# A change to a kernel

A Trainium2 kernel in raw Bass. Each change is traced through the code before it is run; then its result is given, and at the end why.

## The inputs

The reference program's inputs, by name, type and shape:

~~~text
x: float32 [32, 256, 384]
adj: float32 [32, 256, 256]
L0_gnn_Wl: float32 [2, 384, 384]
L0_gnn_bl: float32 [2, 384]
L0_gnn_Ws: float32 [2, 384, 384]
L0_gnn_bs: float32 [2, 384]
L0_gnn_Wr: float32 [2, 384, 384]
L0_gnn_br: float32 [2, 384]
L0_gnn_ln_w: float32 [2, 384]
L0_gnn_ln_b: float32 [2, 384]
L1_gnn_Wq: float32 [384, 384]
L1_gnn_bq: float32 [384]
L1_gnn_Wk: float32 [384, 384]
L1_gnn_bk: float32 [384]
L1_gnn_Wv: float32 [384, 384]
L1_gnn_bv: float32 [384]
L1_gnn_beta: float32 []
~~~

## The kernel

This version passes the check below.

~~~python
from contextlib import ExitStack
import numpy as np
import concourse.bass as bass
from concourse import mybir
F32 = mybir.dt.float32
F32R = mybir.dt.float32r
BF16 = mybir.dt.bfloat16
F16 = mybir.dt.float16
ALU = mybir.AluOpType
ACT = mybir.ActivationFunctionType
AX = mybir.AxisListType
P = 128
NH = 12
VP = 3
SLOTS = 3
EPS_GRAPH = 1e-12
EPS_NORM = 1e-5
EPS_ATTN = 1e-10
MASKED = -9000000000000000.0
BIG = 3.0e38
PARTS = ((0, 0), (0, 1), (1, 0))
HEADS = (0, 4, 8, 9, 1, 5, 2, 6, 10, 11, 3, 7)
ORDER = {
    "pe": """
        turn_y.0-1 attend.5-1 weights.7-1 turn_y.1-1 scores.9-1 a_mix.0-1 attend.6-1 scores.10-1 attend.7-1
        turn_y.2-1 weights.8-1 a_mix.1-1 q.0 weights.9-1 scores.11-1 q.1 q.2 attend.8-1 k.0 weights.10-1 k.1
        turn_h.0 attend.9-1 k.2 weights.11-1 turn_h.1 attend.10-1 v.0 turn_h.2 v.1 attend.11-1 b_scores.0
        b_proj.0 turn_x.0 b_proj.1 turn_x.1 b_proj.2 b_proj.3 b_turn.0 turn_x.2 scores.0 b_proj.4 scores.1
        b_proj.5 weights.0 scores.2 a_scores.0 scores.3 weights.1 b_mix.0 scores.4 attend.0 attend.1 weights.2
        b_mix.1 a_proj.0 scores.5 weights.3 attend.2 a_turn.0 a_proj.1 a_proj.2 attend.3 weights.4 scores.6
        a_proj.3 scores.7 weights.5 a_proj.4 weights.6 attend.4 a_proj.5 scores.8""",
    "act": """
        turn_y.0-1 scores.8-1 weights.7-1 turn_y.1-1 scores.9-1 turn_y.2-1 weights.8-1 scores.10-1 q.0
        weights.9-1 q.1 h_norm.0 q.2 scores.11-1 k.0 weights.10-1 turn_h.0 k.1 k.2 turn_h.1 weights.11-1
        turn_h.2 v.0 v.1 b_proj.0 turn_x.0 b_scores.0 b_proj.1 turn_x.1 b_proj.2 c_norm.0 turn_x.2 b_proj.3
        b_turn.0 scores.0 c_store.0 scores.1 b_proj.4 b_proj.5 weights.0 scores.2 weights.1 scores.3 weights.2
        scores.4 a_scores.0 b_norm.0 a_proj.0 a_turn.0 weights.3 b_apply.0 a_proj.1 scores.5 weights.4
        scores.6 a_proj.2 a_proj.3 weights.5 a_proj.4 b_norm2.0 weights.6 scores.7 a_proj.5""",
    "dve": """
        scores.8-1 turn_y.0-1 a_proj.5-1 attend.5-1 scores.9-1 weights.7-1 turn_y.1-1 a_mix.0-1 scores.10-1
        turn_y.2-1 attend.7-1 weights.8-1 a_mix.1-1 h_norm.0 q.0 scores.11-1 weights.9-1 q.1 q.2 h_apply.0 k.0
        weights.10-1 attend.9-1 turn_h.0 k.1 k.2 turn_h.1 weights.11-1 turn_h.2 attend.11-1 c_sum.0 v.0 v.1
        b_scores.0 c_stat.0 b_proj.0 turn_x.0 b_proj.1 c_stat.1 turn_x.1 b_mask.0 c_norm.0 scores.0 c_apply.0
        b_turn.0 scores.1 turn_x.2 scores.2 b_proj.4 weights.0 b_proj.5 a_scores.0 scores.3 weights.1 b_mix.0
        attend.1 scores.4 weights.2 b_mix.1 b_norm.0 a_mask.0 b_apply.0 a_proj.0 weights.3 a_turn.0 scores.5
        a_proj.1 attend.3 scores.6 weights.4 b_resid.0 b_resid.1 weights.5 b_norm2.0 scores.7 a_proj.4 b_out.0
        weights.6""",
    "pool": """
        q.0 c_sum.0 v.0 v.1 b_turn.0 q.2 b_apply.0 a_turn.0""",
}
SPLITS = {
    "act": """
        a_scores.0 a_scores.0 a_scores.0 a_scores.0 a_scores.0 a_scores.0 a_scores.0 a_scores.0 a_scores.0
        a_proj.1 a_proj.1 a_proj.2 a_proj.2 a_proj.3 a_proj.3 a_proj.4 a_proj.4 a_proj.5
        b_proj.0 b_proj.1 b_proj.2 b_proj.3 b_proj.4 b_proj.5 a_proj.1 a_proj.2 a_proj.3""",
    "dve": """
        a_mask.0 a_mask.0 a_mask.0 a_mask.0 a_mask.0 a_mask.0 a_mask.0 a_mask.0 a_mask.0
        a_proj.1 a_proj.1 a_proj.1 a_proj.1 a_proj.4 a_proj.4 a_proj.4 a_proj.4 a_proj.5
        b_turn.0 b_turn.0 b_proj.4 b_proj.5 b_proj.5 a_mask.0 a_proj.1 a_proj.4 a_proj.4""",
}
STAGE_D = ("c_sum", "c_stat", "c_norm", "c_apply", "c_store")
STAGE_C = ("q", "k", "v", "scores", "weights", "attend")
def schedule(engine, t, batches):
    steps = []
    for word in ORDER[engine].split():
        step, _, late = word.partition("-")
        name, k = step.split(".")
        if name in STAGE_D:
            stage = 3
        elif name in STAGE_C:
            stage = 2
        else:
            stage = 0 if name.startswith("a_") or name == "turn_x" else 1
        at = t - int(late or 0)
        if 0 <= at - stage < batches:
            steps.append((name, int(k), at))
    return steps
def graph_attention_kernel(nc, x, adj, wl, ws, wr, bl, bs, br, ln_w, ln_b,
                           wq, wk, wv, bq, bk, bv, beta, out):
    NB, S, D = x.shape
    NT = S // P
    NC = D // P
    HD = D // NH
    HPG = P // HD
    LAYERS = wl.shape[0]
    TEMPER = float(D) ** -0.5
    SCALE = float(HD) ** -0.5
    assert NT == 2 and NC == 3 and LAYERS == 2 and HD == 32
    x_v = x.rearrange("b (i p) d -> b p i d", p=P)
    adj_v = adj.rearrange("b (i p) j -> b p i j", p=P)
    out_v = out.rearrange("b (i p) d -> b p i d", p=P)
    with ExitStack() as ctx:
        def sb(name, shape, dt=F32):
            return ctx.enter_context(nc.sbuf_tensor(name, shape, dt))
        def bank(name):
            return ctx.enter_context(nc.psum_tensor(name, [P, 512], F32))
        def sem(name):
            return ctx.enter_context(nc.semaphore(name))
        w_graph = [[sb(f"w_graph{l}{p}", [P, NC, 3, D], F32R) for p in "hl"] for l in range(LAYERS)]
        w_qkv = [sb(f"w_qkv{p}", [P, NC, 3, D], F32R) for p in "hl"]
        bias_rows = sb("bias_rows", [P, 3, D], F32R)
        pick_bias = [sb(f"pick_bias{l}", [P, P], F32R) for l in range(LAYERS)]
        ident = sb("ident", [P, P])
        q_bias = sb("q_bias", [P, NC])
        k_bias = sb("k_bias", [P, NC])
        v_bias = sb("v_bias", [P, D])
        g1_col = sb("g1_col", [P, NC])
        b1_col = sb("b1_col", [P, NC])
        g2_row = sb("g2_row", [P, D])
        b2_row = sb("b2_row", [P, D])
        beta_col = sb("beta_col", [P, 1])
        x_in = sb("x_in", [P, NT, D])
        adj_in = sb("adj_in", [P, NT, S])
        hT_ac = [sb(f"hT_ac{p}", [P, NC, S], F32R) for p in "hl"]
        hT_b = [sb(f"hT_b{p}", [P, NC, S], F32R) for p in "hl"]
        expu = sb("expu", [P, NT, S])
        attT = [sb(f"attT{p}", [P, NT, S], F32R) for p in "hl"]
        up = [sb(f"up{p}", [P, NT, P], F32R) for p in "hl"]
        low = [sb(f"low{p}", [P, NT, P], F32R) for p in "hl"]
        hlr = [sb(f"hlr{p}", [P, NT, 2, D], F32R) for p in "hl"]
        self_part = sb("self_part", [P, NT, D])
        mixed = sb("mixed", [P, NT, D])
        normed = sb("normed", [P, NT, D])
        diag_tmp = sb("diag_tmp", [P, NT, P], BF16)
        y_in = sb("y_in", [P, NT, D])
        res = sb("res", [P, NT, D])
        bias_adj = sb("bias_adj", [P, NT, S])
        qk_hi = sb("qk_hi", [P, 2, NC, S], F32R)
        qk_lo = sb("qk_lo", [P, 2, NC, S], F32R)
        q_st = sb("q_st", [P, NH, S], F32R)
        k_st = sb("k_st", [P, NH, S], F32R)
        v_parts = sb("v_parts", [P, NT, NH, VP, HD], BF16)
        v_rest = sb("v_rest", [P, NT, D])
        neg_adj = v_rest[:, :, 0:S]
        masked = sb("masked", [P, NT, S])
        prob = sb("prob", [P, 2, NT, S])
        pT_hi = sb("pT_hi", [P, 2, NT, S], F16)
        pT_lo = sb("pT_lo", [P, 2, NT, S], F16)
        result = sb("result", [P, NT, D])
        att = result[:, :, :].rearrange("p i (h d) -> p i h d", h=NH)
        negmax = sb("negmax", [P, NT])
        ubias = sb("ubias", [P, NT])
        zsum = sb("zsum", [P, NT])
        ssum = sb("ssum", [P, NT])
        diag = sb("diag", [P, NT])
        inv_s = {k: sb(f"inv_s_{k}", [P, NT]) for k in "ab"}
        hmin = sb("hmin", [P, NT, NH])
        hsum = sb("hsum", [P, NT, NH])
        hinv = sb("hinv", [P, NT, NH])
        norms = ("a", "b", "y", "c")
        stats = {k: sb(f"stats_{k}", [P, NT, 6]) for k in norms}
        mv = {k: sb(f"mv_{k}", [P, NT, 2]) for k in norms}
        var = {k: sb(f"var_{k}", [P, NT]) for k in "ab"}
        var.update({k: mv[k][:, :, 1] for k in "yc"})
        eps = {"a": EPS_GRAPH, "b": EPS_GRAPH, "y": EPS_NORM, "c": EPS_NORM}
        shift = sb("shift", [P, NT])
        inv_s2 = {k: sb(f"inv_s2_{k}", [P, NT]) for k in "ab"}
        eps_col = {EPS_GRAPH: sb("eps_graph", [P, 1]), EPS_NORM: sb("eps_norm", [P, 1])}
        lnv = {k: sb(f"lnv_{k}", [P, NT]) for k in norms}
        y0 = {k: sb(f"y0_{k}", [P, NT]) for k in norms}
        tmp = {k: sb(f"tmp_{k}", [P, NT]) for k in norms}
        rstd = {k: sb(f"rstd_{k}", [P, NT]) for k in norms}
        def flat(ap):
            return ap.rearrange("p i j -> p (i j)")[:, 0:D]
        staging = [flat(prob[:, 0, :, :]), flat(prob[:, 1, :, :]), flat(bias_adj[:, :, :])]
        staging += [y_in[:, i, :] for i in range(NT)] + [flat(masked[:, :, :])]
        staging += [buf[:, i, :] for buf in (res, result, v_rest) for i in range(NT)]
        BATCH = 3 * NC
        bank_w = [bank("bank_w0"), bank("bank_w1")]
        bank_u = bank("bank_u")
        bank_t = bank("bank_t")
        bank_m = bank("bank_m")
        bank_s = bank("bank_s")
        bank_p = bank("bank_p")
        bank_o = bank("bank_o")
        s_setup = sem("s_setup")
        s_const = sem("s_const")
        s_stage = [sem(f"s_stage{n}") for n in range(3)]
        s_w_hi, s_split = sem("s_w_hi"), sem("s_split")
        s_pool_c = sem("s_pool_c")
        s_xa, s_xb = sem("s_xa"), sem("s_xb")
        s_adj = {k: sem(f"s_adj_{k}") for k in "abc"}
        s_tx_pe, s_tx_hi, s_tx_lo = sem("s_tx_pe"), sem("s_tx_hi"), sem("s_tx_lo")
        s_th_pe, s_th_f, s_th_lo = sem("s_th_pe"), sem("s_th_f"), sem("s_th_lo")
        s_ty_pe, s_ty_hi, s_ty_lo = sem("s_ty_pe"), sem("s_ty_hi"), sem("s_ty_lo")
        s_u, s_ub, s_exp, s_em = sem("s_u"), sem("s_ub"), sem("s_exp"), sem("s_em")
        s_proj, s_proj_hi, s_proj_rd = sem("s_proj"), sem("s_proj_hi"), sem("s_proj_rd")
        s_at, s_at_hi, s_at_lo, s_cut = sem("s_at"), sem("s_at_hi"), sem("s_at_lo"), sem("s_cut")
        s_mix, s_mix_rd = sem("s_mix"), sem("s_mix_rd")
        s_var = {k: sem(f"s_var_{k}") for k in norms}
        s_ln = {k: sem(f"s_ln_{k}") for k in norms}
        s_y0 = {k: sem(f"s_y0_{k}") for k in norms}
        s_self, s_diag = sem("s_self"), sem("s_diag")
        s_shift, s_scaled, s_affine, s_affine_mid = sem("s_shift"), sem("s_scaled"), sem("s_affine"), sem("s_affine_mid")
        s_hinv, s_csum, s_csum_mid = sem("s_hinv"), sem("s_csum"), sem("s_csum_mid")
        s_h1, s_resid, s_y = sem("s_h1"), sem("s_resid"), sem("s_y")
        s_res, s_badj = sem("s_res"), sem("s_badj")
        s_qk, s_qk_hi, s_qk_lo = sem("s_qk"), sem("s_qk_hi"), sem("s_qk_lo")
        s_stack = {k: [sem(f"s_stack_{k}{r}") for r in range(HPG)] for k in "qk"}
        s_v, s_v_hi, s_v_rd, s_v_all, s_v_mid = sem("s_v"), sem("s_v_hi"), sem("s_v_rd"), sem("s_v_all"), sem("s_v_mid")
        s_sc, s_msk, s_prob = sem("s_sc"), sem("s_msk"), sem("s_prob")
        s_pt, s_pt_hi, s_pt_lo = sem("s_pt"), sem("s_pt_hi"), sem("s_pt_lo")
        s_pv, s_att = sem("s_pv"), sem("s_att")
        s_out_ok, s_out = sem("s_out_ok"), sem("s_out")
        s_dve, s_pool = sem("s_dve"), sem("s_pool")
        def wait(eng, s, count):
            if count > 0:
                eng.wait_ge(s, count)
        STACKED = 16 * SLOTS
        def layer_a(t):
            return 2 * t
        def layer_b(t):
            return 2 * t - 1
        def run(steps, todo):
            for name, k, at in todo:
                if name in steps:
                    steps[name](at, k)
        def pipeline(eng, order, body):
            latest = max(int(word.partition("-")[2] or 0) for word in ORDER[order].split())
            anchors = SPLITS.get(order, "").split()
            for t in range(NB + 3 + latest):
                todo = []
                if order == "pool" and t < 3:
                    todo.append(("split", t, t))
                for name, k, at in schedule(order, t, NB):
                    if order == "pe" and (name, k, at) in (("b_proj", 0, 1), ("q", 0, 2)):
                        todo.append(("split", at, t))
                    todo.append((name, k, at))
                    if order == "dve" and (name, k, at) == ("turn_x", 2, 0):
                        todo.append(("constants", 0, t))
                    for piece, anchor in enumerate(anchors):
                        if anchor == f"{name}.{k}" and at == (0, 0, 1)[piece // BATCH]:
                            todo.append(("split", piece, t))
                body(t, todo)
        block = ctx.enter_context(nc.Block())
        @block.sync
        def _(sp):
            def stack(c, which):
                side = "qk".index(which)
                wait(sp, s_qk_lo, NC * (2 * c + side + 1))
                for r in range(HPG):
                    for slot in range(SLOTS):
                        part = (qk_hi, (qk_lo, qk_hi)[side], (qk_hi, qk_lo)[side])[slot]
                        sp.dma_start((q_st, k_st)[side][slot * HD:(slot + 1) * HD, r::HPG, :].bitcast(F32),
                                     part[r * HD:(r + 1) * HD, side, :, :].bitcast(F32)).then_inc(s_stack[which][r], 16)
            def body(t):
                in_a, in_b, in_c = t < NB, 1 <= t <= NB, 2 <= t <= NB + 1
                if in_c:
                    wait(sp, s_em, 2 * (layer_a(t - 1) + 1) if t <= NB
                         else 2 * (layer_b(t - 1) + 1))
                    sp.dma_start(adj_in[:, :, :], adj_v[t - 2]).then_inc(s_adj["c"], 16)
                if in_a:
                    wait(sp, s_resid, (t - 1) * NT)
                    if t == 1:
                        sp.wait_ge(s_tx_pe, NC)
                    sp.dma_start(x_in[:, :, :], x_v[t]).then_inc(s_xa, 16)
                if in_c:
                    stack(t - 2, "q")
                if in_b:
                    if in_c:
                        wait(sp, s_badj, t - 1)
                    else:
                        wait(sp, s_em, 2 * (layer_a(t - 1) + 1))
                    sp.dma_start(adj_in[:, :, :], adj_v[t - 1]).then_inc(s_adj["b"], 16)
                if t == 1:
                    load(2)
                if in_c:
                    stack(t - 2, "k")
                if in_b:
                    if in_a:
                        wait(sp, s_tx_pe, NC * (t + 1))
                    else:
                        wait(sp, s_resid, (t - 1) * NT)
                    sp.dma_start(x_in[:, :, :], x_v[t - 1]).then_inc(s_xb, 16)
                if in_a:
                    if in_b:
                        wait(sp, s_em, 2 * (layer_b(t) + 1))
                    sp.dma_start(adj_in[:, :, :], adj_v[t]).then_inc(s_adj["a"], 16)
            def load(n):
                mats = [w[n] for w in (wl, ws, wr)] if n < LAYERS else (wq, wk, wv)
                for k in range(BATCH):
                    q = BATCH * n + k
                    wait(sp, s_split, q - len(staging) + 1)
                    sp.dma_start(staging[q % len(staging)], mats[k // NC][k % NC * P:(k % NC + 1) * P, :]
                                 ).then_inc(s_stage[n], 16)
            def body_and_weights(t):
                body(t)
                if t == 0:
                    load(0)
                    load(1)
            for t in range(NB + 2):
                body_and_weights(t)
            sp.wait_ge(s_out, 16 * NB)
        @block.tensor
        def _(pe):
            def mm(dst, lhsT, rhs, start, stop):
                return nc.tensor.matmul(dst, lhsT, rhs, start=start, stop=stop)
            def turn_x(t, k):
                pe.wait_ge(s_xa, 16 * (t + 1))
                wait(pe, s_th_lo, NC * t) if k == 0 else None
                wait(pe, s_tx_lo, NC * t + k)
                for i in range(NT):
                    last = nc.tensor.transpose(bank_t[:, i * P:(i + 1) * P], x_in[:, i, k * P:(k + 1) * P], ident[:, :])
                last.then_inc(s_tx_pe, 1)
            def turn_h(t, k):
                pe.wait_ge(s_h1, NT * t)
                if k == 0:
                    wait(pe, s_ty_lo, NC * (t - 1))
                    pe.wait_ge(s_tx_lo, NC * t)
                wait(pe, s_th_lo, NC * (t - 1) + k)
                for i in range(NT):
                    last = nc.tensor.transpose(bank_t[:, i * P:(i + 1) * P], normed[:, i, k * P:(k + 1) * P], ident[:, :])
                last.then_inc(s_th_pe, 1)
            def turn_y(t, k):
                pe.wait_ge(s_y, NT * t)
                if k == 0:
                    pe.wait_ge(s_th_lo, NC * t)
                    if t != NB:
                        pe.wait_ge(s_tx_lo, NC * (t + 1))
                wait(pe, s_ty_lo, NC * (t - 1) + k)
                for i in range(NT):
                    last = nc.tensor.transpose(bank_t[:, i * P:(i + 1) * P], y_in[:, i, k * P:(k + 1) * P], ident[:, :])
                last.then_inc(s_ty_pe, 1)
            def graph_scores(n, hT, ready):
                ready()
                wait(pe, s_at_lo, n)
                for i in range(NT):
                    for c in range(NC):
                        for a, b in PARTS:
                            last = mm(bank_u[:, i * S:(i + 1) * S], hT[a][:, c, i * P:(i + 1) * P], hT[b][:, c, :],
                                      c == 0 and (a, b) == PARTS[0], c == NC - 1 and (a, b) == PARTS[-1])
                last.then_inc(s_u, 1)
            def a_scores(t, _k):
                graph_scores(layer_a(t), hT_ac, lambda: pe.wait_ge(s_tx_lo, NC * (t + 1)))
            def b_scores(t, _k):
                graph_scores(layer_b(t), hT_b, lambda: pe.wait_ge(s_th_lo, NC * t))
            def projection(n, layer, hT, j):
                m, i = j // 2, j % 2
                if j in (2, 3):
                    pe.wait_ge(s_proj_rd, 4 * n + j - 1)
                if j >= 4:
                    pe.wait_ge(s_self, 2 * n + j - 3)
                for c in range(NC):
                    for a, b in PARTS:
                        mm(bank_w[i][:, 0:D], hT[a][:, c, i * P:(i + 1) * P], w_graph[layer][b][:, c, m, :],
                           c == 0 and (a, b) == PARTS[0], False)
                mm(bank_w[i][:, 0:D], pick_bias[layer][:, :], bias_rows[:, m, :], False, True).then_inc(s_proj, 1)
            def a_proj(t, j):
                if j < 2:
                    wait(pe, s_proj_rd, 4 * layer_a(t) - 1 + j)
                if j == 0:
                    pe.wait_ge(s_tx_lo, NC * (t + 1))
                if t == 0 and j % 2 == 0:
                    pe.wait_ge(s_split, NC * (j // 2 + 1))
                projection(layer_a(t), 0, hT_ac, j)
            def b_proj(t, j):
                if j < 2:
                    wait(pe, s_proj_rd, 4 * layer_b(t) - 1 + j)
                    wait(pe, s_v_rd, NT * (t - 1) - 1 + j)
                if j == 0:
                    pe.wait_ge(s_th_lo, NC * t)
                projection(layer_b(t), 1, hT_b, j)
            def graph_turn(n):
                pe.wait_ge(s_em, 2 * (n + 1))
                for j in range(NT):
                    for i in range(NT):
                        last = nc.tensor.transpose(bank_u[:, j * S + i * P:j * S + (i + 1) * P],
                                                   expu[:, i, j * P:(j + 1) * P], ident[:, :])
                last.then_inc(s_at, 1)
            def mix(n, i):
                pe.wait_ge(s_cut, n + 1)
                pe.wait_ge(s_proj_rd, 4 * (n + 1))
                wait(pe, s_mix_rd, 2 * n + i)
                other = 1 - i
                terms = ((up, i, None, i, 0), (low, i, None, i, 1), (attT, other, i, other, i))
                count = 0
                for src, jb, ib, j, side in terms:
                    for a, b in PARTS:
                        w = src[a][:, jb, :] if ib is None else src[a][:, jb, ib * P:(ib + 1) * P]
                        last = mm(bank_m[:, 0:D], w, hlr[b][:, j, side, :], count == 0, count == 8)
                        count += 1
                last.then_inc(s_mix, 1)
            def qk(t, side, g):
                s, j = t - 2, NC * side + g
                if j == 0:
                    pe.wait_ge(s_ty_lo, NC * (t - 1))
                if j < 2:
                    last_layer = layer_b(t - 1) if t == NB + 1 else layer_a(t - 1)
                    pe.wait_ge(s_proj_rd, 4 * last_layer + 3 + j)
                else:
                    pe.wait_ge(s_qk_lo, 6 * s + j - 1)
                for c in range(NC):
                    for a, b in PARTS:
                        last = mm(bank_w[j % 2][:, 0:S], w_qkv[a][:, c, side, g * P:(g + 1) * P], hT_ac[b][:, c, :],
                                  c == 0 and (a, b) == PARTS[0], c == NC - 1 and (a, b) == PARTS[-1])
                last.then_inc(s_qk, 1)
            def v(t, i):
                s = t - 2
                pe.wait_ge(s_qk_lo, 6 * s + 5 + i)
                for c in range(NC):
                    for a, b in PARTS:
                        last = mm(bank_w[i][:, 0:D], hT_ac[a][:, c, i * P:(i + 1) * P], w_qkv[b][:, c, 2, :],
                                  c == 0 and (a, b) == PARTS[0], c == NC - 1 and (a, b) == PARTS[-1])
                last.then_inc(s_v, 1)
            def scores(t, k):
                s, h = t - 2, HEADS[k]
                if k == 0 or HEADS[k - 1] % HPG != h % HPG:
                    pe.wait_ge(s_stack["q"][h % HPG], STACKED * (s + 1))
                    pe.wait_ge(s_stack["k"][h % HPG], STACKED * (s + 1))
                wait(pe, s_msk, NT * (NH * s + k))
                for i in range(NT):
                    last = mm(bank_s[:, i * S:(i + 1) * S], q_st[0:SLOTS * HD, h, i * P:(i + 1) * P],
                              k_st[0:SLOTS * HD, h, :], True, True)
                last.then_inc(s_sc, 1)
            def weights(t, h):
                s = t - 2
                pe.wait_ge(s_prob, NT * (NH * s + h + 1))
                wait(pe, s_pt_lo, NH * s + h)
                for j in range(NT):
                    for i in range(NT):
                        last = nc.tensor.transpose(bank_p[:, j * S + i * P:j * S + (i + 1) * P],
                                                   prob[:, h % 2, i, j * P:(j + 1) * P], ident[:, :])
                last.then_inc(s_pt, 1)
            def attend(t, k):
                s, h, b = t - 2, HEADS[k], k % 2
                pe.wait_ge(s_pt_lo, NH * s + k + 1)
                if k == 0:
                    pe.wait_ge(s_v_all, NT * (s + 1))
                if b == 0:
                    wait(pe, s_att, NH // 2 * s + k // 2)
                for i in range(NT):
                    at = (2 * i + b) * VP * HD
                    for j in range(NT):
                        vp = v_parts[:, j, h, :, :].rearrange("p a d -> p (a d)")
                        mm(bank_o[:, at:at + VP * HD], pT_hi[:, b, j, i * P:(i + 1) * P], vp, j == 0, False)
                        last = mm(bank_o[:, at:at + 2 * HD], pT_lo[:, b, j, i * P:(i + 1) * P], vp[:, 0:2 * HD],
                                  False, j == NT - 1)
                last.then_inc(s_pv, 1)
            steps = {
                "split": lambda t, n: pe.wait_ge(s_setup, n + 1),
                "turn_x": turn_x, "turn_h": turn_h, "turn_y": turn_y,
                "a_scores": a_scores, "b_scores": b_scores, "a_proj": a_proj, "b_proj": b_proj,
                "a_turn": lambda t, k: graph_turn(layer_a(t)), "b_turn": lambda t, k: graph_turn(layer_b(t)),
                "a_mix": lambda t, k: mix(layer_a(t), k), "b_mix": lambda t, k: mix(layer_b(t), k),
                "q": lambda t, k: qk(t, 0, k), "k": lambda t, k: qk(t, 1, k), "v": v, "scores": scores, "weights": weights, "attend": attend,
            }
            pe.wait_ge(s_pool_c, 3)
            pipeline(pe, "pe", lambda t, todo: run(steps, todo))
        @block.scalar
        def _(act):
            nc.scalar.preload_act_table_set("natural_log_exp_and_others")
            for m, b in enumerate((bl, bs, br)):
                for half in range(2):
                    act.dma_start((self_part, self_part, mixed)[m][32 * half:32 * half + LAYERS, m % 2, :], b
                                  ).then_inc(s_const, 16)
            for col, v in ((q_bias, bq), (k_bias, bk), (g1_col, ln_w[0, :]), (b1_col, ln_b[0, :])):
                act.dma_start(col[:, :], v.rearrange("(g p) -> p g", p=P), allow_slow_non_contiguous=True
                              ).then_inc(s_const, 16)
            for row, v in ((v_bias, bv), (g2_row, ln_w[1, :]), (b2_row, ln_b[1, :]), (beta_col, beta)):
                act.dma_start(row[:, :], v.partition_broadcast(P)).then_inc(s_const, 16)
            def split(_t, piece):
                n, k = piece // BATCH, piece % BATCH
                if k == 0:
                    act.wait_ge(s_stage[n], 16 * BATCH)
                w = (w_graph[0], w_graph[1], w_qkv)[n]
                nc.scalar.activation(w[0][:, k % NC, k // NC, :], staging[piece % len(staging)], ACT.Copy).then_inc(s_w_hi, 1)
            def turn_x(t, k):
                act.wait_ge(s_tx_pe, NC * t + k + 1)
                if k == 0:
                    wait(act, s_v, NT * (t - 1))
                nc.scalar.activation(hT_ac[0][:, k, :], bank_t[:, 0:S], ACT.Copy).then_inc(s_tx_hi, 1)
            def turn_y(t, k):
                act.wait_ge(s_ty_pe, NC * (t - 1) + k + 1)
                if k == 0 and t != NB:
                    act.wait_ge(s_proj, 6 * layer_a(t) + 6)
                nc.scalar.activation(hT_ac[0][:, k, :], bank_t[:, 0:S], ACT.Copy).then_inc(s_ty_hi, 1)
            def turn_h(t, k):
                act.wait_ge(s_th_pe, NC * (t - 1) + k + 1)
                f = mixed[:, 0, 0:S] if k == 0 else (mixed[:, 1, 0:S] if k == 1 else self_part[:, 0, 0:S])
                for dst in (f, hT_b[0][:, k, :]):
                    nc.scalar.activation(dst, bank_t[:, 0:S], ACT.Relu, bias=b1_col[:, k:k + 1],
                                         scale=g1_col[:, k:k + 1]).then_inc(s_th_f, 1)
            def graph_exp(n):
                act.wait_ge(s_ub, n + 1)
                wait(act, s_at, n)
                for i in range(NT):
                    nc.scalar.activation(expu[:, i, :], bank_u[:, i * S:(i + 1) * S], ACT.Exp, bias=ubias[:, i:i + 1],
                                         scale=TEMPER, accum_out=zsum[:, i:i + 1]).then_inc(s_exp, 1)
            def proj_hi(n, j):
                m, i = j // 2, j % 2
                act.wait_ge(s_proj, 6 * n + j + 1)
                if m == 1:
                    act.wait_ge(s_diag, NT * (n + 1))
                    wait(act, s_mix_rd, 2 * n)
                    nc.scalar.activation(self_part[:, i, :], bank_w[i][:, 0:D], ACT.Copy,
                                         scale=diag[:, i:i + 1]).then_inc(s_self, 1)
                else:
                    if j == 0:
                        wait(act, s_mix, 2 * n)
                    nc.scalar.activation(hlr[0][:, i, m // 2, :], bank_w[i][:, 0:D], ACT.Copy).then_inc(s_proj_hi, 1)
            def graph_turn(n):
                act.wait_ge(s_at, n + 1)
                wait(act, s_mix, 2 * n)
                wait(act, s_cut, n)
                nc.scalar.activation(attT[0][:, :, :].rearrange("p j i -> p (j i)"), bank_u[:, :], ACT.Copy).then_inc(s_at_hi, 1)
            def root(k, index):
                act.wait_ge(s_var[k], (index + 1) * (NT if k in "yc" else 1))
                nc.scalar.activation(lnv[k][:, :], var[k] if k in "yc" else var[k][:, :], ACT.Ln,
                                     bias=eps_col[eps[k]][:, :]).then_inc(s_ln[k], 1)
                act.wait_ge(s_ln[k], index + 1)
                nc.scalar.activation(y0[k][:, :], lnv[k][:, :], ACT.Exp, scale=-0.5).then_inc(s_y0[k], 1)
            def b_apply(t, _k):
                act.wait_ge(s_shift, t)
                for i in range(NT):
                    nc.scalar.activation(normed[:, i, :], mixed[:, i, :], ACT.Identity, bias=shift[:, i:i + 1],
                                         scale=rstd["b"][:, i:i + 1]).then_inc(s_scaled, 1)
            def c_norm(t, _k):
                root("c", t - 3)
            def c_store(t, _k):
                act.wait_ge(s_out_ok, (t - 2) * NT)
                act.dma_start(out_v[t - 3], result[:, :, :]).then_inc(s_out, 16)
            def qk(t, side, g):
                s, j = t - 2, NC * side + g
                act.wait_ge(s_qk, 6 * s + j + 1)
                if g == 0:
                    for r in range(HPG):
                        wait(act, s_stack["qk"[side]][r], STACKED * s)
                nc.scalar.activation(qk_hi[:, side, g, :], bank_w[j % 2][:, 0:S], ACT.Identity,
                                     bias=(q_bias, k_bias)[side][:, g:g + 1]).then_inc(s_qk_hi, 1)
            def v(t, i):
                s = t - 2
                act.wait_ge(s_v, NT * s + i + 1)
                if i == 0:
                    wait(act, s_pv, NH * s)
                nc.scalar.activation(v_parts[:, i, :, 0, :], bank_w[i][:, 0:D].rearrange("p (h d) -> p h d", h=NH),
                                     ACT.Copy).then_inc(s_v_hi, 1)
            def scores(t, h):
                s = t - 2
                wait(act, s_pt, NH * s + max(h - 1, 0))
                for i in range(NT):
                    act.wait_ge(s_msk, NT * (NH * s + h) + i + 1)
                    nc.scalar.activation(prob[:, h % 2, i, :], masked[:, i, :], ACT.Exp, bias=hmin[:, i, h:h + 1],
                                         scale=-1.0, accum_out=hsum[:, i, HEADS[h]:HEADS[h] + 1]).then_inc(s_prob, 1)
            def weights(t, h):
                s = t - 2
                act.wait_ge(s_pt, NH * s + h + 1)
                wait(act, s_pv, NH * s + max(h - 1, 0))
                nc.scalar.activation(pT_hi[:, h % 2, :, :].rearrange("p j i -> p (j i)"), bank_p[:, :], ACT.Copy).then_inc(s_pt_hi, 1)
            steps = {
                "split": split, "turn_x": turn_x, "turn_h": turn_h, "turn_y": turn_y,
                "a_scores": lambda t, k: graph_exp(layer_a(t)), "b_scores": lambda t, k: graph_exp(layer_b(t)),
                "a_proj": lambda t, k: proj_hi(layer_a(t), k), "b_proj": lambda t, k: proj_hi(layer_b(t), k),
                "a_turn": lambda t, k: graph_turn(layer_a(t)), "b_turn": lambda t, k: graph_turn(layer_b(t)),
                "h_norm": lambda t, k: root("a", t - 1), "b_norm": lambda t, k: root("b", t - 1),
                "b_norm2": lambda t, k: root("y", t - 1), "b_apply": b_apply, "c_norm": c_norm, "c_store": c_store,
                "q": lambda t, k: qk(t, 0, k), "k": lambda t, k: qk(t, 1, k), "v": v, "scores": scores, "weights": weights,
            }
            pipeline(act, "act", lambda t, todo: run(steps, todo))
        @block.vector
        def _(dve):
            ve = nc.vector
            links = [0]
            def mark(ins):
                ins.then_inc(s_dve, 1)
                links[0] += 1
            def settle():
                dve.wait_ge(s_dve, links[0])
            def link(ins):
                mark(ins)
                settle()
            def constants(_t, _k):
                dve.wait_ge(s_pool_c, 3)
                for e, col in eps_col.items():
                    link(ve.memset(col[:, :], e))
                for l in range(LAYERS):
                    link(ve.tensor_tensor(pick_bias[l][:, :], ident[:, l:l + 1].to_broadcast([P, P]),
                                          ident[:, 32 + l:33 + l].to_broadcast([P, P]), ALU.add))
                dve.wait_ge(s_const, 16 * 14)
                for m, src in ((slice(0, 2), self_part[:, 0:2, :]), (slice(2, 3), mixed[:, 0:1, :])):
                    link(ve.tensor_copy(bias_rows[0:LAYERS, m, :], src[0:LAYERS]))
                    link(ve.tensor_copy(bias_rows[32:32 + LAYERS, m, :], src[32:32 + LAYERS]))
                    link(ve.tensor_tensor(bias_rows[32:32 + LAYERS, m, :], src[32:32 + LAYERS],
                                          bias_rows[32:32 + LAYERS, m, :], ALU.subtract))
                link(ve.tensor_scalar(beta_col[:, :], beta_col[:, :], 1.0 / SCALE, None, ALU.mult))
            def split(_t, piece):
                n, k = piece // BATCH, piece % BATCH
                w = (w_graph[0], w_graph[1], w_qkv)[n]
                dve.wait_ge(s_w_hi, piece + 1)
                ve.tensor_tensor(w[1][:, k % NC, k // NC, :], staging[piece % len(staging)],
                                 w[0][:, k % NC, k // NC, :], ALU.subtract).then_inc(s_split, 1)
                if k == BATCH - 1:
                    dve.wait_ge(s_split, piece + 1)
                    dve.sem_inc(s_setup, 1)
            def turn_x(t, k):
                dve.wait_ge(s_tx_hi, NC * t + k + 1)
                ve.tensor_tensor(hT_ac[1][:, k, :], bank_t[:, 0:S], hT_ac[0][:, k, :], ALU.subtract).then_inc(s_tx_lo, 1)
            def turn_y(t, k):
                dve.wait_ge(s_ty_hi, NC * (t - 1) + k + 1)
                ve.tensor_tensor(hT_ac[1][:, k, :], bank_t[:, 0:S], hT_ac[0][:, k, :], ALU.subtract).then_inc(s_ty_lo, 1)
            def turn_h(t, k):
                dve.wait_ge(s_th_f, 2 * (NC * (t - 1) + k + 1))
                f = mixed[:, 0, 0:S] if k == 0 else (mixed[:, 1, 0:S] if k == 1 else self_part[:, 0, 0:S])
                ve.tensor_tensor(hT_b[1][:, k, :], f, hT_b[0][:, k, :], ALU.subtract).then_inc(s_th_lo, 1)
            def graph_scores(n):
                dve.wait_ge(s_u, n + 1)
                link(ve.tensor_reduce(negmax[:, :], bank_u[:, :].rearrange("p (i j) -> p i j", i=NT), AX.X, ALU.max, negate=True))
                ve.tensor_scalar(ubias[:, :], negmax[:, :], TEMPER, None, ALU.mult).then_inc(s_ub, 1)
            def graph_mask(n, k, count):
                wait(dve, s_self, 2 * n)
                dve.wait_ge(s_adj[k], count)
                for i in range(NT):
                    dve.wait_ge(s_exp, 2 * n + i + 1)
                    ve.scalar_tensor_tensor(expu[:, i, :], expu[:, i, :], 1.0, adj_in[:, i, :], ALU.mult, ALU.mult,
                                            accum_out=ssum[:, i:i + 1]).then_inc(s_em, 1)
                dve.wait_ge(s_em, 2 * (n + 1))
                mark(ve.scalar_tensor_tensor(inv_s[k][:, :], zsum[:, :], EPS_ATTN, ssum[:, :], ALU.mult, ALU.add))
                for i in range(NT):
                    ve.scalar_tensor_tensor(diag_tmp[:, i, :], expu[:, i, i * P:(i + 1) * P], 1.0, ident[:, :],
                                            ALU.mult, ALU.mult, accum_out=diag[:, i:i + 1]).then_inc(s_diag, 1)
                settle()
                link(ve.reciprocal(inv_s[k][:, :], inv_s[k][:, :]))
                mark(ve.tensor_tensor(inv_s2[k][:, :], inv_s[k][:, :], inv_s[k][:, :], ALU.mult))
            def projection(n, j):
                m, i = j // 2, j % 2
                if m != 1:
                    dve.wait_ge(s_proj_hi, 4 * n + (j if m == 0 else j - 2) + 1)
                    ve.tensor_tensor(hlr[1][:, i, m // 2, :], bank_w[i][:, 0:D], hlr[0][:, i, m // 2, :],
                                     ALU.subtract).then_inc(s_proj_rd, 1)
            def graph_turn(n):
                dve.wait_ge(s_at_hi, n + 1)
                ve.tensor_tensor(attT[1][:, :, :].rearrange("p j i -> p (j i)"), bank_u[:, :],
                                 attT[0][:, :, :].rearrange("p j i -> p (j i)"), ALU.subtract).then_inc(s_at_lo, 1)
            def mix(n, i, k):
                dve.wait_ge(s_mix, 2 * n + i + 1)
                dve.wait_ge(s_self, 2 * (n + 1))
                ve.tensor_tensor(mixed[:, i, :], bank_m[:, 0:D], self_part[:, i, :], ALU.add).then_inc(s_mix_rd, 1)
                dve.wait_ge(s_mix_rd, 2 * n + i + 1)
                mark(ve.bn_stats(stats[k][:, i, :], mixed[:, i, :]))
            def refine(k, index, factor=None):
                v = var[k] if k in "yc" else var[k][:, :]
                y, t1, t2 = y0[k][:, :], tmp[k][:, :], rstd[k][:, :]
                dve.wait_ge(s_y0[k], index + 1)
                mark(ve.scalar_tensor_tensor(t1, v, eps[k], y, ALU.add, ALU.mult))
                if factor is not None:
                    mark(ve.tensor_tensor(t2, y, factor, ALU.mult))
                settle()
                link(ve.scalar_tensor_tensor(t1, t1, -0.5, y, ALU.mult, ALU.mult))
                link(ve.scalar_tensor_tensor(t2, t1, 1.5, y if factor is None else t2, ALU.add, ALU.mult))
            def graph_norm(k):
                settle()
                for i in range(NT):
                    mark(ve.bn_aggr(mv[k][:, i, :], stats[k][:, i, :]))
                settle()
                ve.tensor_tensor(var[k][:, :], mv[k][:, :, 1], inv_s2[k][:, :], ALU.mult).then_inc(s_var[k], 1)
            def h_apply(t, _k):
                refine("a", t - 1, inv_s["a"][:, :])
                for i in range(NT):
                    ve.tensor_scalar(normed[:, i, :], mixed[:, i, :], mv["a"][:, i, 0:1], rstd["a"][:, i:i + 1],
                                     ALU.subtract, ALU.mult).then_inc(s_h1, 1)
            def b_apply(t, _k):
                refine("b", t - 1, inv_s["b"][:, :])
                ve.scalar_tensor_tensor(shift[:, :], mv["b"][:, :, 0], -1.0, rstd["b"][:, :], ALU.mult, ALU.mult
                                        ).then_inc(s_shift, 1)
            def b_resid(t, i):
                if i == 0:
                    dve.wait_ge(s_xb, 16 * t)
                dve.wait_ge(s_affine, NT * (t - 1) + i + 1)
                ve.scalar_tensor_tensor(normed[:, i, :], normed[:, i, :], 0.0, x_in[:, i, :],
                                        ALU.max, ALU.add).then_inc(s_resid, 1)
                dve.wait_ge(s_resid, NT * (t - 1) + i + 1)
                mark(ve.bn_stats(stats["y"][:, i, :], normed[:, i, :]))
            def b_norm2(t, _k):
                settle()
                for i in range(NT):
                    ve.bn_aggr(mv["y"][:, i, :], stats["y"][:, i, :]).then_inc(s_var["y"], 1)
            def b_out(t, _k):
                refine("y", t - 1)
                if t != 1:
                    dve.wait_ge(s_res, t - 1)
                for i in range(NT):
                    ve.tensor_scalar(y_in[:, i, :], normed[:, i, :], mv["y"][:, i, 0:1], rstd["y"][:, i:i + 1],
                                     ALU.subtract, ALU.mult).then_inc(s_y, 1)
            def qk(t, side, g):
                s, j = t - 2, NC * side + g
                dve.wait_ge(s_qk_hi, 6 * s + j + 1)
                ve.scalar_tensor_tensor(qk_lo[:, side, g, :], bank_w[j % 2][:, 0:S],
                                        (q_bias, k_bias)[side][:, g:g + 1], qk_hi[:, side, g, :],
                                        ALU.add, ALU.subtract).then_inc(s_qk_lo, 1)
            def v(t, i):
                s = t - 2
                dve.wait_ge(s_v_hi, NT * s + i + 1)
                if i == 0:
                    dve.wait_ge(s_badj, s + 1)
                ve.tensor_tensor(v_rest[:, i, :].rearrange("p (h d) -> p h d", h=NH),
                                 bank_w[i][:, 0:D].rearrange("p (h d) -> p h d", h=NH),
                                 v_parts[:, i, :, 0, :], ALU.subtract).then_inc(s_v_rd, 1)
            def scores(t, h):
                s = t - 2
                dve.wait_ge(s_sc, NH * s + h + 1)
                if h == 0:
                    dve.wait_ge(s_badj, s + 1)
                wait(dve, s_prob, NT * (NH * s + h))
                for i in range(NT):
                    ve.tensor_tensor_reduce(masked[:, i, :], bank_s[:, i * S:(i + 1) * S], bias_adj[:, i, :],
                                            -SCALE, BIG, ALU.add, ALU.min, hmin[:, i, h:h + 1]).then_inc(s_msk, 1)
            def weights(t, h):
                s = t - 2
                dve.wait_ge(s_pt_hi, NH * s + h + 1)
                ve.tensor_tensor(pT_lo[:, h % 2, :, :].rearrange("p j i -> p (j i)"), bank_p[:, :],
                                 pT_hi[:, h % 2, :, :].rearrange("p j i -> p (j i)"), ALU.subtract).then_inc(s_pt_lo, 1)
            def attend(t, k):
                if k % 2 == 1:
                    s, a, b = t - 2, HEADS[k - 1], HEADS[k]
                    if k == 1:
                        wait(dve, s_out, 16 * s)
                    dve.wait_ge(s_pv, NH * s + k + 1)
                    ve.tensor_reduce(att[:, :, a:b + 1:b - a, :],
                                     bank_o[:, 0:NT * 2 * VP * HD].rearrange("p (i h a d) -> p i h d a", i=NT, h=2, a=VP),
                                     AX.X, ALU.add).then_inc(s_att, 1)
            def c_sum(t, _k):
                s = t - 3
                dve.wait_ge(s_prob, NT * NH * (s + 1))
                ve.reciprocal(hinv[:, :, :], hsum[:, :, :]).then_inc(s_hinv, 1)
            def c_stat(t, i):
                dve.wait_ge(s_csum, NT * (t - 3) + i + 1)
                mark(ve.bn_stats(stats["c"][:, i, :], result[:, i, :]))
            def c_norm(t, _k):
                settle()
                for i in range(NT):
                    ve.bn_aggr(mv["c"][:, i, :], stats["c"][:, i, :]).then_inc(s_var["c"], 1)
            def c_apply(t, _k):
                refine("c", t - 3)
                for i in range(NT):
                    ve.tensor_scalar(result[:, i, :], result[:, i, :], mv["c"][:, i, 0:1], rstd["c"][:, i:i + 1],
                                     ALU.subtract, ALU.mult).then_inc(s_out_ok, 1)
            def a_mask(t, _k):
                graph_mask(layer_a(t), "a", 16 * (t + 1))
            def b_mask(t, _k):
                graph_mask(layer_b(t), "b", 16 * t)
            steps = {
                "split": split, "constants": constants, "turn_x": turn_x, "turn_h": turn_h, "turn_y": turn_y,
                "a_scores": lambda t, k: graph_scores(layer_a(t)), "b_scores": lambda t, k: graph_scores(layer_b(t)),
                "a_mask": a_mask, "b_mask": b_mask,
                "a_proj": lambda t, k: projection(layer_a(t), k), "b_proj": lambda t, k: projection(layer_b(t), k),
                "a_turn": lambda t, k: graph_turn(layer_a(t)), "b_turn": lambda t, k: graph_turn(layer_b(t)),
                "a_mix": lambda t, k: mix(layer_a(t), k, "a"), "b_mix": lambda t, k: mix(layer_b(t), k, "b"),
                "h_norm": lambda t, k: graph_norm("a"), "b_norm": lambda t, k: graph_norm("b"),
                "h_apply": h_apply, "b_apply": b_apply, "b_resid": b_resid,
                "b_norm2": b_norm2, "b_out": b_out, "c_sum": c_sum, "c_stat": c_stat, "c_norm": c_norm, "c_apply": c_apply,
                "q": lambda t, k: qk(t, 0, k), "k": lambda t, k: qk(t, 1, k), "v": v, "scores": scores, "weights": weights, "attend": attend,
            }
            pipeline(dve, "dve", lambda t, todo: run(steps, todo))
        @block.gpsimd
        def _(pool):
            gp = nc.gpsimd
            gp.memset(bias_rows[:, :, :].bitcast(F32), 0.0).then_inc(s_pool_c, 1)
            gp.memset(ident[:, :], 1.0).then_inc(s_pool_c, 1)
            pool.wait_ge(s_pool_c, 2)
            gp.affine_select(out=ident[:, :], in_=ident[:, :], pattern=[[-1, P]], compare_op=ALU.is_equal, fill=0.0,
                             base=0, channel_multiplier=1).then_inc(s_pool_c, 1)
            pool.wait_ge(s_pool_c, 3)
            pool.wait_ge(s_setup, 1)
            def graph_turn(n):
                pool.wait_ge(s_at_lo, n + 1)
                wait(pool, s_mix, 2 * n)
                for part in range(2):
                    blocks = attT[part][:, :, :].rearrange("p j (i q) -> p (j i) q", i=NT)[:, 0::3, :]
                    for dst, sign in ((up, 1), (low, -1)):
                        ins = gp.affine_select(out=dst[part][:, :, :], in_=blocks, pattern=[[0, NT], [-sign, P]],
                                               compare_op=ALU.is_gt, fill=0.0, base=0, channel_multiplier=sign)
                ins.then_inc(s_cut, 1)
            def q(t, g):
                s = t - 2
                if g == 0:
                    pool.wait_ge(s_adj["c"], 16 * (s + 1))
                    wait(pool, s_msk, NT * NH * s)
                    wait(pool, s_v_all, NT * s)
                    gp.tensor_scalar(neg_adj[:, :, :], adj_in[:, :, :], 0.0, MASKED / SCALE, ALU.is_le, ALU.mult
                                     ).then_inc(s_pool, 1)
                    gp.tensor_scalar(bias_adj[:, :, :], adj_in[:, :, :], 0.0, beta_col[:, 0:1], ALU.max, ALU.mult
                                     ).then_inc(s_pool, 1)
                    pool.wait_ge(s_pool, 2 * (s + 1))
                    gp.tensor_tensor(bias_adj[:, :, :], bias_adj[:, :, :], neg_adj[:, :, :], ALU.add).then_inc(s_badj, 1)
                if g == 2:
                    pool.wait_ge(s_y, NT * (s + 1))
                    wait(pool, s_csum, NT * s)
                    gp.tensor_tensor(res[:, :, :], y_in[:, :, :], v_bias[:, :].unsqueeze(1).to_broadcast([P, NT, D]),
                                     ALU.add).then_inc(s_res, 1)
            def b_apply(t, _k):
                s = t - 1
                for i in range(NT):
                    pool.wait_ge(s_scaled, NT * s + i + 1)
                    gp.tensor_tensor(normed[:, i, :], normed[:, i, :], g2_row[:, :], ALU.mult).then_inc(s_affine_mid, 1)
                for i in range(NT):
                    pool.wait_ge(s_affine_mid, NT * s + i + 1)
                    gp.tensor_tensor(normed[:, i, :], normed[:, i, :], b2_row[:, :], ALU.add).then_inc(s_affine, 1)
            def c_sum(t, _k):
                s = t - 3
                pool.wait_ge(s_hinv, s + 1)
                pool.wait_ge(s_att, NH // 2 * (s + 1))
                for i in range(NT):
                    gp.tensor_tensor(att[:, i, :, :], att[:, i, :, :],
                                     hinv[:, i, :].unsqueeze(2).to_broadcast([P, NH, HD]), ALU.mult).then_inc(s_csum_mid, 1)
                for i in range(NT):
                    pool.wait_ge(s_csum_mid, NT * s + i + 1)
                    gp.tensor_tensor(result[:, i, :], result[:, i, :], res[:, i, :], ALU.add).then_inc(s_csum, 1)
            def v(t, i):
                s = t - 2
                pool.wait_ge(s_v_rd, NT * s + i + 1)
                wait(pool, s_pv, NH * s)
                rest = v_rest[:, i, :].rearrange("p (h d) -> p h d", h=NH)
                gp.tensor_copy(v_parts[:, i, :, 1, :], rest).then_inc(s_v_mid, 1)
                pool.wait_ge(s_v_mid, NT * s + i + 1)
                gp.tensor_tensor(v_parts[:, i, :, 2, :], rest, v_parts[:, i, :, 1, :], ALU.subtract).then_inc(s_v_all, 1)
            steps = {
                "a_turn": lambda t, k: graph_turn(layer_a(t)), "b_turn": lambda t, k: graph_turn(layer_b(t)),
                "q": q, "v": v, "b_apply": b_apply, "c_sum": c_sum,
                "split": lambda t, n: pool.wait_ge(s_setup, n + 1),
            }
            pipeline(pool, "pool", lambda t, todo: run(steps, todo))
_WEIGHTS_T = ("L0_gnn_Wl", "L0_gnn_Ws", "L0_gnn_Wr")
_INS = ["x", "adj", "L0_gnn_Wl", "L0_gnn_Ws", "L0_gnn_Wr", "L0_gnn_bl", "L0_gnn_bs", "L0_gnn_br",
        "L0_gnn_ln_w", "L0_gnn_ln_b", "L1_gnn_Wq", "L1_gnn_Wk", "L1_gnn_Wv", "L1_gnn_bq", "L1_gnn_bk",
        "L1_gnn_bv", "L1_gnn_beta"]
def kernel(**inputs):
    import concourse.bacc as _bacc
    from concourse.bass_utils import run_bass_kernel_spmd as _run
    nc = _bacc.Bacc("TRN2", target_bir_lowering=False, num_devices=1)
    arrays, args = {}, []
    for name in _INS:
        a = np.asarray(inputs[name])
        if name in _WEIGHTS_T:
            a = a.transpose(0, 2, 1)
        if a.ndim == 0:
            a = a.reshape(1)
        a = np.ascontiguousarray(a)
        arrays[f"in_{name}"] = a
        args.append(nc.dram_tensor(f"in_{name}", a.shape, mybir.dt.from_np(a.dtype), kind="ExternalInput").ap())
    shape = arrays["in_x"].shape
    args.append(nc.dram_tensor("out_0", shape, F32, kind="ExternalOutput").ap())
    graph_attention_kernel(nc, *args)
    r = _run(nc, [arrays], core_ids=[0])
    return r.results[0]["out_0"]
~~~

## The check

Each version is built for the chip and then run in the instruction-level simulator with its race detector on. The run must end, and the outputs must be finite and agree with the reference within bounds. A version can fail by a data race, a semaphore race, a deadlock, NaN or inf, wrong values, a read of memory that it has not written, or a refusal by the build. The simulator fills memory that was never written with NaN and refuses most reads of bytes that still belong to an earlier tile.

## Change 1, to the kernel above

~~~diff
--- before.py
+++ after.py
@@ -476,15 +476,13 @@
                 nc.scalar.activation(hT_ac[0][:, k, :], bank_t[:, 0:S], ACT.Copy).then_inc(s_ty_hi, 1)
             def turn_h(t, k):
                 act.wait_ge(s_th_pe, NC * (t - 1) + k + 1)
-                f = mixed[:, 0, 0:S] if k == 0 else (mixed[:, 1, 0:S] if k == 1 else self_part[:, 0, 0:S])
-                for dst in (f, hT_b[0][:, k, :]):
+                for dst in (hT_b[0][:, k, :], bank_t[:, 0:S]):
                     nc.scalar.activation(dst, bank_t[:, 0:S], ACT.Relu, bias=b1_col[:, k:k + 1],
                                          scale=g1_col[:, k:k + 1]).then_inc(s_th_f, 1)
             def graph_exp(n):
                 act.wait_ge(s_ub, n + 1)
-                wait(act, s_at, n)
-                for i in range(NT):
-                    nc.scalar.activation(expu[:, i, :], bank_u[:, i * S:(i + 1) * S], ACT.Exp, bias=ubias[:, i:i + 1],
+                for i in range(NT):
+                    nc.scalar.activation(bank_u[:, i * S:(i + 1) * S], bank_u[:, i * S:(i + 1) * S], ACT.Exp, bias=ubias[:, i:i + 1],
                                          scale=TEMPER, accum_out=zsum[:, i:i + 1]).then_inc(s_exp, 1)
             def proj_hi(n, j):
                 m, i = j // 2, j % 2
@@ -599,18 +597,18 @@
                 ve.tensor_tensor(hT_ac[1][:, k, :], bank_t[:, 0:S], hT_ac[0][:, k, :], ALU.subtract).then_inc(s_ty_lo, 1)
             def turn_h(t, k):
                 dve.wait_ge(s_th_f, 2 * (NC * (t - 1) + k + 1))
-                f = mixed[:, 0, 0:S] if k == 0 else (mixed[:, 1, 0:S] if k == 1 else self_part[:, 0, 0:S])
-                ve.tensor_tensor(hT_b[1][:, k, :], f, hT_b[0][:, k, :], ALU.subtract).then_inc(s_th_lo, 1)
+                ve.tensor_tensor(hT_b[1][:, k, :], bank_t[:, 0:S], hT_b[0][:, k, :], ALU.subtract).then_inc(s_th_lo, 1)
             def graph_scores(n):
                 dve.wait_ge(s_u, n + 1)
                 link(ve.tensor_reduce(negmax[:, :], bank_u[:, :].rearrange("p (i j) -> p i j", i=NT), AX.X, ALU.max, negate=True))
                 ve.tensor_scalar(ubias[:, :], negmax[:, :], TEMPER, None, ALU.mult).then_inc(s_ub, 1)
             def graph_mask(n, k, count):
                 wait(dve, s_self, 2 * n)
+                wait(dve, s_at, n)
                 dve.wait_ge(s_adj[k], count)
-                for i in range(NT):
-                    dve.wait_ge(s_exp, 2 * n + i + 1)
-                    ve.scalar_tensor_tensor(expu[:, i, :], expu[:, i, :], 1.0, adj_in[:, i, :], ALU.mult, ALU.mult,
+                dve.wait_ge(s_exp, 2 * (n + 1))
+                for i in range(NT):
+                    ve.scalar_tensor_tensor(expu[:, i, :], bank_u[:, i * S:(i + 1) * S], 1.0, adj_in[:, i, :], ALU.mult, ALU.mult,
                                             accum_out=ssum[:, i:i + 1]).then_inc(s_em, 1)
                 dve.wait_ge(s_em, 2 * (n + 1))
                 mark(ve.scalar_tensor_tensor(inv_s[k][:, :], zsum[:, :], EPS_ATTN, ssum[:, :], ALU.mult, ALU.add))
~~~

### Trace

1. The diff, hunk by hunk.
- ACT `turn_h`: the scratch `f` (`mixed`, `self_part`) goes. The two Relus now write `hT_b[0][:, k, :]` and then `bank_t[:, 0:S]` in place, each incrementing `s_th_f`.
- ACT `graph_exp`: `wait(act, s_at, n)` goes. Exp writes `bank_u` in place instead of `expu`.
- DVE `turn_h`: the first input becomes `bank_t[:, 0:S]`.
- DVE `graph_mask`: gains `wait(dve, s_at, n)` and waits once on `s_exp` for `2 * (n + 1)`. It reads `bank_u` and writes `expu`.

2. Legality. Both ACT writes into PSUM are F32, a 4-byte dtype. The DVE subtract has one PSUM input (`bank_t`) and one SBUF input (`hT_b[0]`). The mask has `bank_u` and `adj_in`, so it also has one PSUM input. S = 256, so `bank_u[:, i*S:(i+1)*S]` covers columns 0-255 and 256-511 of a 512-column bank. No allocation changes.

3. ACT `turn_h`, the two instructions as neighbours. The loop is `for dst in (hT_b[0][:, k, :], bank_t[:, 0:S])`, after the single wait `act.wait_ge(s_th_pe, NC * (t - 1) + k + 1)`. At t=1, k=0 the wait is for 1.
- The first Relu reads `bank_t` and writes `hT_b[0]` (`s_th_f` becomes 1).
- The second reads `bank_t` and overwrites it (`s_th_f` becomes 2).

Does the second depend on the first? It reads nothing the first writes, so there is no read-after-write. It writes the bytes the first reads: a write after a read on one engine, with no wait between. The order written is the right one, since the reverse would apply Relu and the affine twice. The Trainium skill's page "PSUM — Partial Sum Buffer" states that the ScalarE queue is strict FIFO. Both instructions stream columns 0-255 in the same order at the same rate. The second writes column c only after its own read of c, which follows the first's read of c. The stale-data warning in "VectorE: DVE Perf Modes" concerns a same-engine read-after-write, which this is not. The values come out right. The pair rests on queue order alone, without a semaphore, and the Trainium skill does not say how the race detector treats it. This stays as a residual risk.

4. DVE reading `bank_t` in `turn_h`. The line `dve.wait_ge(s_th_f, 2 * (NC * (t - 1) + k + 1))` asks for 2, 4, 6 at t=1 and 8, 10, 12 at t=2. Could increments of a later k fill the count? ACT's k+1 waits on `s_th_pe`, and PE's k+1 waits `wait(pe, s_th_lo, NC * (t - 1) + k)`, which DVE raises after this very read. So 2(k+1) means both Relus of k have completed. DVE then reads relu(g·x+b) in fp32 and subtracts the rounded high part, the same value `f` held.

5. Next PE writers of `bank_t`. The bank is now in use until `s_th_lo`.
- `turn_h` k+1 waits `s_th_lo` as in step 4.
- `turn_x` at k=0 has `wait(pe, s_th_lo, NC * t)`: 3 at t=1, after all three `turn_h` of that step.
- `turn_y` at k=0 has `pe.wait_ge(s_th_lo, NC * t)`, including t=NB.

The later k follow on PE behind those waits. All writers are transposes, with no accumulation onto ACT's data. Every writer is held by `s_th_lo`.

6. What went with `f`. Its writes to `mixed` and `self_part` are gone, and so are its reads. The remaining readers get their bytes elsewhere: for example, `mix` reads `self_part` written by `proj_hi` (`s_self`), and `h_apply` and `b_apply` read `mixed` written by DVE `mix`. No wait was removed in this hunk, and fewer accesses remain.

7. In-place Exp on `bank_u`. Layers run n = 0 (a, t=0), 1 (b, t=1), 2 (a, t=1), 3 (b, t=2), up to `layer_b(NB)`. ACT waits `s_ub >= n + 1`. DVE raises `s_ub` after `link(ve.tensor_reduce(... bank_u ...))`, which itself followed `s_u >= n + 1`. So PE's writes and DVE's max read are complete before ACT touches the bank. The two Exps use disjoint columns on one engine. `zsum` was last read by the `inv_s` instruction of n-1, which is followed by `settle()` on DVE ahead of `graph_scores(n)`.

8. The removed `wait(act, s_at, n)`. It protected `expu` from being overwritten while the transposes of layer n-1 read it. ACT no longer writes `expu`, and DVE, the new first writer, carries `wait(dve, s_at, n)`. Did ACT need it for `bank_u`? PE's `graph_scores(n)` has `wait(pe, s_at_lo, n)`. `s_at_lo` follows `s_at_hi`, which follows `s_at`, so `s_u >= n+1` already implies `s_at >= n`. That holds for n=1 (`s_at_lo` 1) through the last layer. The new DVE wait is therefore already met when reached and cannot block.

9. DVE reading `bank_u` in `graph_mask`. Could the read of i=0 overlap ACT's write of i=1 in the same bank? `dve.wait_ge(s_exp, 2 * (n + 1))` asks for 2 at n=0, 4 at n=1 and 6 at n=2, which covers both Exps. Exps of n+1 need `s_ub >= n+2`, raised later on DVE, so they cannot fill the count. ACT's next access to `bank_u` is `graph_turn`, behind `s_at >= n + 1`. PE's next write is `graph_turn(n)`, behind `pe.wait_ge(s_em, 2 * (n + 1))`, which both DVE reads raise on completion. The bank passes PE, DVE, ACT, DVE, PE, ACT, DVE with a semaphore at each hand-over.

10. `expu` and values. DVE writes both halves of `expu` as exp·adj, the same product as before. The `diag_tmp` reads follow `dve.wait_ge(s_em, 2 * (n + 1))`. The earlier DVE readers of n-1 ended under `settle()`. The score matmuls open each half with `start` true at c=0, and half 0 is complete before half 1 opens, so ACT's data in the bank is overwritten. `adj_in` is still released by `s_em`.

11. Deadlock. The mask's first instruction now waits for both Exps. The old loop needed both before `s_em` reached `2 * (n + 1)`, and ACT issues them back to back with no wait between. All increments keep their counts: `s_th_f` two per k, `s_exp` and `s_em` two per layer. No new cycle forms.

12. Weighing. Every cross-engine access to `bank_t`, `bank_u` and `expu` is ordered by waits, and the arithmetic is unchanged. The riskiest cross-engine access is DVE's read of `bank_u`, closed by `dve.wait_ge(s_exp, 2 * (n + 1))`. The one pair without a semaphore is the ACT write to `bank_t` directly after ACT's own read of it. If anything fails it would be that pair, reported as a data race at t=1, k=0. The version is expected to pass.

Verdict before the run: it passes the check (chance of passing: 66 in 100).

### Result

The version passed the check. It also gave the right result on a Trainium2 chip.

## Why change 1 passed

A near version failed with a data race:

~~~text
PsumBankConflict: PSUM bank conflict (core 0): DVE READ(bank_u) and the earlier Activation WRITE(bank_u) both use PSUM bank 2, partitions 0-31, and nothing orders them: the earlier instruction is Activation instruction #19 and engine DVE is only synchronized with Activation instructions through #18.
Prior Instruction I-20047 : ACT Activation out=[dt.float32@bank_u_set+256:[[512, 128], [1, 256]], dt.float32@zsum_set+1:[[2, 128], [1, 1]]] in=[dt.float32@bank_u_set+256:[[512, 128], [1, 256]], dt.float32@ubias_set+1:[[2, 128], [1, 1]], 0.05103103630798288, 0] func=ActivationFunctionType.Exp  update:S[s_exp]++1
[cut]
~~~

From that version to this one:

~~~diff
--- before.py
+++ after.py
@@ -607,6 +607,6 @@
                 wait(dve, s_at, n)
                 dve.wait_ge(s_adj[k], count)
-                for i in range(NT):
-                    dve.wait_ge(s_exp, 2 * n + i + 1)
+                dve.wait_ge(s_exp, 2 * (n + 1))
+                for i in range(NT):
                     ve.scalar_tensor_tensor(expu[:, i, :], bank_u[:, i * S:(i + 1) * S], 1.0, adj_in[:, i, :], ALU.mult, ALU.mult,
                                             accum_out=ssum[:, i:i + 1]).then_inc(s_em, 1)
~~~

The place most at risk is `bank_u`. After the change ScalarE's Exp writes the bank in place, half by half, and VectorE's mask reads it. The line that keeps this right is `dve.wait_ge(s_exp, 2 * (n + 1))`, placed before the loop. It asks for 2, 4, 6 at n = 0, 1, 2, so both Exps have completed before the first read.

The near version kept `dve.wait_ge(s_exp, 2 * n + i + 1)` inside the loop, so i=0 waited for one Exp only. The message names I-20047, the Exp on `bank_u_set+256`, which is i=1 (columns 256-511). VectorE was synchronized only through #18, likely the i=0 Exp. The VectorE instruction is cut from the message; it is likely the i=0 mask read of columns 0-255.

The rule is in the message and in the Trainium skill's page "PSUM — Partial Sum Buffer", which agree: two engines on one bank and quadrant collide even at disjoint columns, so the guard goes by bank. The per-half wait was safe in the original kernel because Exp wrote `expu` in SBUF and the mask touched no PSUM. The next writer of the bank, PE's `graph_turn`, is held by `pe.wait_ge(s_em, 2 * (n + 1))`.

The trace in hindsight. Step 9 decided it: it asked whether the i=0 read could overlap the i=1 Exp in one bank and closed that with the whole-bank `s_exp` wait. 

Step 3 left one doubt open: the two `turn_h` Relus, where the second overwrites `bank_t` after the first reads it, with no wait between. Its argument from streaming "at the same rate" was an inference resting on queue order. The simulator run settles that the race detector accepted this pair. The chip run gave the right result, which supports the pair in this kernel without establishing a general rule.

To carry over. When a change moves an intermediate from SBUF into a PSUM bank, recheck every per-slice wait on it. Where the slices share a bank and quadrant, the reading engine must wait for all of the other engine's accesses to that bank that are not ordered after its read, not only its own columns.
